# A change to a kernel

A Trainium2 kernel in Tile. Each change is traced through the code before it is run; then its result is given, and at the end why.

## The inputs

From the reference program:

~~~python
kernel_name = 'mk_decoder_preln_d2_seqx_r8_2ca469'
~~~

The reference program's inputs, by name, type and shape:

~~~text
x: float32 [8, 256, 256]
ctx_2048: float32 [8, 64, 256]
mask_BxSx4224_bf0: bool [8, 256, 528]
L0_attn_wq: float32 [256, 256]
L0_attn_bq: float32 [256]
L0_attn_wk: float32 [256, 256]
L0_attn_bk: float32 [256]
L0_attn_wv: float32 [256, 256]
L0_attn_bv: float32 [256]
L0_attn_wo: float32 [256, 256]
L0_attn_bo: float32 [256]
L0_xattn_wq: float32 [256, 256]
L0_xattn_wk: float32 [256, 256]
L0_xattn_wv: float32 [256, 256]
L0_xattn_wo: float32 [256, 256]
L0_ffn_router_weight: float32 [8, 256]
L0_ffn_w_in: float32 [8, 1024, 256]
L0_ffn_w_out: float32 [8, 256, 512]
L0_ffn_bias: float32 [256]
L1_attn_Wq: float32 [16, 256, 16]
L1_attn_bq: float32 [16, 16]
L1_attn_Wk: float32 [4, 256, 16]
L1_attn_bk: float32 [4, 16]
L1_attn_Wv: float32 [4, 256, 16]
L1_attn_bv: float32 [4, 16]
L1_xattn_Wq: float32 [256, 256]
L1_xattn_bq: float32 [256]
L1_xattn_Wkv: float32 [256, 512]
L1_xattn_bkv: float32 [512]
L1_xattn_Wp: float32 [256, 256]
L1_xattn_bp: float32 [256]
L1_ffn_w_router: float32 [256, 16]
L1_ffn_we1: float32 [16, 256, 128]
L1_ffn_we3: float32 [16, 256, 128]
L1_ffn_we2: float32 [16, 128, 256]
L1_ffn_ws1: float32 [256, 512]
L1_ffn_ws3: float32 [256, 512]
L1_ffn_ws2: float32 [512, 256]
~~~

## The kernel

This version passes the check below. Parts that the changes do not touch are left out, as marked.

~~~python
from contextlib import ExitStack
import numpy as np
import concourse.bass as bass
import concourse.tile as tile
from concourse import mybir
from concourse._compat import with_exitstack
from concourse.masks import make_causal_mask, make_identity
F32 = mybir.dt.float32
F32R = mybir.dt.float32r
BF16 = mybir.dt.bfloat16
F16 = mybir.dt.float16
U32 = mybir.dt.uint32
I32 = mybir.dt.int32
U16 = mybir.dt.uint16
U8 = mybir.dt.uint8
AF = mybir.ActivationFunctionType
ALU = mybir.AluOpType
AX = mybir.AxisListType
PSUM = bass.MemoryType.PSUM
DRAM = bass.MemoryType.DRAM
P = 128
B, S, D = 8, 256, 256
M = 64
H, HD = 16, 16
GQ = 4
G = 4
GT = B * S // G
NT = GT // P
BG = B // G
KD = D // P
E0, K0, H0 = 8, 2, 512
E1, K1, H1, HS1 = 16, 4, 128, 512
EPS = 1e-5
MASKED = -1e30
ROUND = 1.5 * 2.0**23
TWO_1024 = float(np.array([1024, 1024], np.float16).view(np.float32)[0])
LN255 = float(np.log(255.0))
LN_UP = float(np.log(16384.0))
PAIRS = ((0, 0), (0, 1), (1, 0))
VP = 3 * HD + 1
@with_exitstack
def decoder(ctx: ExitStack, tc: tile.TileContext, t: dict, out: bass.AP):
    nc = tc.nc
    const = ctx.enter_context(tc.tile_pool(name="const", bufs=1))
    raws = ctx.enter_context(tc.tile_pool(name="weights", bufs=2))
    xp = ctx.enter_context(tc.tile_pool(name="resid", bufs=1))
    shared = ctx.enter_context(tc.tile_pool(name="shared", bufs=2))
    small = ctx.enter_context(tc.tile_pool(name="small", bufs=4))
    dram_rows = ctx.enter_context(tc.tile_pool(name="rows", bufs=1, space=DRAM))
    dram = ctx.enter_context(tc.tile_pool(name="scratch", bufs=2, space=DRAM))
    split_pool = ctx.enter_context(ExitStack())
    ws = [None]
    def open_split(name, bufs):
        ws[0] = split_pool.enter_context(tc.tile_pool(name=f"split_{name}", bufs=bufs))
# ... lines 55 to 57 left out
    def open_psum(phase, name, same=(), **banks):
        of_tag.clear()
        for tag, bufs in banks.items():
            psum[tag] = phase.enter_context(
                tc.tile_pool(name=f"ps_{tag}_{name}", bufs=bufs, space=PSUM)
            )
        of_tag.update({tag: "mm" for tag in same})
    def in_psum(tag, shape, name, dtype=F32):
        tag = of_tag.get(tag, tag)
        return psum[tag].tile(shape, dtype, tag=tag, name=name)
    def bank(tag):
        return psum["sc"].tile([P, 512], F32, tag="sc", name=f"sc_{tag}")
    def turned(shape, name, dtype=F32):
        return in_psum("tp", shape, name, dtype)
    def product(shape, name):
        return in_psum("mm", shape, name)
    flip = [0]
    def evacuate(dst, src):
        flip[0] ^= 1
        if flip[0]:
            nc.vector.tensor_copy(dst, src)
        else:
            nc.scalar.copy(dst, src)
# ... lines 81 to 83 left out
    for g in range(G):
        xg = xp.tile([P, NT, D], F32, tag=f"x{g}", name=f"x{g}")
        nc.sync.dma_start(xg, x_tok[g])
        xs.append(xg)
    def load_rows(dst, src):
        n = src.shape[-1]
        view = dst.rearrange("p (k n) -> p k n", n=n)
        nc.sync.dma_start(view, src.rearrange("(k p) n -> p k n", p=P))
        return view
    def load_row(name, src):
        row = const.tile([P, src.shape[-1]], F32, tag=name, name=name)
        nc.sync.dma_start(row, src.partition_broadcast(P))
        return row
    def load_cols(name, src):
        cols = const.tile(list(src.shape), F32, tag=name, name=name)
        nc.sync.dma_start(cols, src)
        return cols
    def high(dst, src, scale=1.0, bias=None):
        if bias is not None:
            nc.scalar.activation(dst, src, AF.Identity, bias=bias, scale=float(scale))
        elif scale != 1.0:
            nc.scalar.mul(dst, src, float(scale))
        else:
            nc.scalar.copy(dst, src)
    def low(dst, src, h, scale=1.0, bias=None):
        h = h.bitcast(F32)
        if bias is not None:
            assert scale == 1.0
            nc.vector.scalar_tensor_tensor(dst, src, bias, h, ALU.add, ALU.subtract)
        elif scale != 1.0:
            nc.vector.scalar_tensor_tensor(dst, src, float(scale), h, ALU.mult, ALU.subtract)
        else:
            nc.vector.tensor_tensor(dst, src, h, ALU.subtract)
    def load_split(name, src, scale=1.0):
        n = src.shape[-1]
        raw = raws.tile([P, KD, n], F32, tag="raw", name=f"raw_{name}", bufs=2)
        nc.sync.dma_start(raw, src.rearrange("(k p) n -> p k n", p=P))
        h = ws[0].tile([P, KD, n], F32R, tag="ws", name=f"{name}_h")
        l = ws[0].tile([P, KD, n], F32R, tag="ws", name=f"{name}_l")
        high(h, raw, scale)
        low(l, raw, h, scale)
        return h, l
# ... lines 126 to 133 left out
    ident = const.tile([P, P], F32, tag="ident", name="ident")
    make_identity(nc, ident)
    causal = raws.tile([P, P], F32, tag="raw", name="causal", bufs=2)
    make_causal_mask(nc, causal, MASKED)
    ident4 = const.tile([P, 4, P], BF16, tag="ident4", name="ident4")
    nc.gpsimd.tensor_copy(ident4, ident.unsqueeze(1).to_broadcast([P, 4, P]))
    ident_bf = ident4[:, 0]
    causal4 = const.tile([P, 4, P], BF16, tag="causal4", name="causal4")
    nc.gpsimd.tensor_copy(causal4, causal.unsqueeze(1).to_broadcast([P, 4, P]))
    causal_bf = causal4[:, 0]
    ones = const.tile([P, P], BF16, tag="ones", name="ones")
    nc.vector.memset(ones, 1.0)
    earlier = const.tile([P, P], BF16, tag="earlier", name="earlier")
    nc.vector.tensor_scalar(earlier, causal, MASKED / 2, None, ALU.is_le)
    blank = const.tile([P, 2, D + 4], F32, tag="blank", name="blank")
    nc.vector.memset(blank.bitcast(I32), 1 << 20)
    nc.gpsimd.memset(blank[:, :, :D], 0.0)
    minus_half = const.tile([P, NT], F32, tag="minus_half", name="minus_half")
    nc.gpsimd.memset(minus_half, -0.5)
    pos_i = const.tile([P, S], I32, tag="pos_i", name="pos_i")
    nc.gpsimd.iota(pos_i, pattern=[[1, S]], base=0, channel_multiplier=0)
    pos = const.tile([P, S], F32, tag="pos", name="pos")
    nc.vector.tensor_copy(pos, pos_i)
    region = const.tile([P, E1], F32, tag="region", name="region")
    nc.vector.tensor_scalar(region, pos[:, :E1], float(B * S), None, ALU.mult)
    def load_context(pool, name):
        kv = pool.tile([M, B, D], F32, tag="ctx_kv", name=f"ctx_kv_{name}", bufs=1)
        nc.sync.dma_start(kv, t["ctx"].rearrange("b m d -> m b d"))
        ct = pool.tile([P, KD, B * M], F32, tag="ctx_t", name=f"ctx_t_{name}", bufs=1)
        for k in range(KD):
            tp = turned([P, B, M], f"ctx_t_{name}{k}")
            for b in range(B):
                nc.tensor.transpose(tp[:, b, :], kv[:, b, k * P : (k + 1) * P], ident[:M, :M])
            evacuate(ct[:, k, :], tp.rearrange("p b m -> p (b m)"))
        return kv, ct
    def norm_pairs(first, n_tiles, name, rows=None):
        name = f"{name}_{first}"
        g, at = divmod(first, NT)
        xg = xs[g][:, at : at + n_tiles, :]
        stats = small.tile([P, NT, 6], F32, tag="stats", name=f"stats_{name}")
        mv = small.tile([P, NT, 2], F32, tag="mv", name=f"mv_{name}")
        for n in range(n_tiles):
            nc.vector.bn_stats(stats[:, n, :], xg[:, n, :])
            nc.vector.bn_aggr(mv[:, n, :], stats[:, n, :])
        rstd = small.tile([P, NT], F32, tag="rstd", name=f"rstd_{name}")
        some = slice(0, n_tiles)
        nc.gpsimd.tensor_scalar(rstd[:, some], mv[:, some, 1], EPS, None, ALU.add)
        nc.gpsimd.tensor_tensor(rstd[:, some], rstd[:, some], minus_half[:, some], ALU.pow)
        for n in range(0, n_tiles, 2):
            if rows is None:
                xn = shared.tile([P, 2, D], F32, tag="xn", name=f"xn_{name}{n}")
            else:
                xn = rows[:, n : n + 2, :D]
            tp = turned([P, KD, 2, P], f"tpx_{name}{n}")
            for i in range(2):
                nc.vector.tensor_scalar(
                    xn[:, i, :], xg[:, n + i, :], mv[:, n + i, 0:1], rstd[:, n + i : n + i + 1],
                    ALU.subtract, ALU.mult,
                )
                for k in range(KD):
                    nc.tensor.transpose(tp[:, k, i, :], xn[:, i, k * P : (k + 1) * P], ident)
            yield n, tp.rearrange("p k i q -> p k (i q)")
    def normalised2(first, n_tiles, name, pool, bufs=2, rows=None, tag="x"):
        shape = [P, KD, n_tiles * P]
        xh = pool.tile(shape, F32R, tag=f"{tag}h", name=f"xh_{name}{first}", bufs=bufs)
        xl = pool.tile(shape, F32R, tag=f"{tag}l", name=f"xl_{name}{first}", bufs=bufs)
        for n, tp in norm_pairs(first, n_tiles, name, rows):
            cols = slice(n * P, (n + 2) * P)
            high(xh[:, :, cols], tp)
            low(xl[:, :, cols], tp, xh[:, :, cols])
        return xh, xl
    def project2(ps, lhs, rhs, lcols, rcols, ks=range(KD)):
        ks = list(ks)
        for k in ks:
            for i, (a, b) in enumerate(PAIRS):
                nc.tensor.matmul(
                    ps, lhs[a][:, k, lcols], rhs[b][:, k, rcols],
                    start=(k == ks[0] and i == 0), stop=(k == ks[-1] and i == 2),
                )
    def add_row(g, row):
        for n in range(NT):
            nc.gpsimd.tensor_tensor(xs[g][:, n, :], xs[g][:, n, :], row, ALU.add)
    def per_head(ap):
        return ap.unsqueeze(2).to_broadcast([P, H, HD])
    def tile_cols(n):
        return slice(n * P, (n + 1) * P)
    def advance(stream):
        if stream is not None:
            next(stream, None)
    def finish_stream(stream):
        if stream is not None:
            for _ in stream:
                pass
    STACKED = ((0, 0, 0, 1, 1, 2), (0, 1, 2, 0, 1, 0))
    ALIBI_ROW = 6 * HD
    SOON = 200
    RING = 3
    def stacked(st, parts, heads, b, which):
        rows = parts.rearrange("c (d h) s -> (c d) h s", h=heads)
# ... lines 233 to 243 left out
    def split_heads(work, name, g, x2, w2, bias, chunks, rows, q):
        scr = dram.tile([3, chunks * rows, GT], BF16, tag=f"scr_{q}", name=f"scr{q}_{name}{g}")
        for c in range(chunks):
            ps = product([P, GT], f"qk{q}_{name}{g}{c}")
            project2(ps[:rows], w2, x2, slice(c * rows, (c + 1) * rows), slice(None))
            three = work.tile([P, 3, GT], BF16, tag="three", name=f"three{q}_{name}{g}{c}", bufs=2)
            f = work.tile([P, GT], F32, tag="qkf", name=f"qkf{q}_{name}{g}{c}", bufs=2)
# ... lines 251 to 262 left out
    def split_values(work, name, g, x2, w2, row, heads):
        v = work.tile([P, NT, heads, VP], BF16, tag="v3", name=f"v3_{name}{g}", bufs=3)
# ... lines 265 to 267 left out
        for n in range(0, NT, per):
# ... lines 269 to 271 left out
            f = work.tile([P, per, heads, HD], F32, tag="vf", name=f"vf_{name}{g}{n}", bufs=2)
# ... lines 273 to 283 left out
    def attention(name, work, ring, top_row, ahead, kv_head, finish, each_slot=None):
        HU = 4
        NU = H // HU
        qk, values, nms, es, ets, os = {}, {}, {}, {}, {}, {}
        def prepare(g):
            x = yield from ahead(g, qk)
            values[g] = x
        def load(s):
            g, b = divmod(s, BG)
            while g not in qk:
                wanted[0] = max(wanted[0], g)
                next(every)
            scr_q, scr_k, k_heads = qk[g]
            stacked(ring[s % RING][0], scr_q, H, b, 0)
            stacked(ring[s % RING][1], scr_k, k_heads, b, 1)
        def maxima(s, c):
            tag = f"{name}{s}{c}"
            qst, kst = ring[s % RING]
            if c == 0:
                nms[s] = work.tile([P, 2, H], F32, tag="nm", name=f"nm_{tag}", bufs=3)
            nm = nms[s]
            def head(ps, h, qi, first):
                nc.tensor.matmul(
                    ps, qst[:top_row, h, qi * P : (qi + 1) * P],
                    kst[:top_row, kv_head(h), : (qi + 1) * P], start=first, stop=False,
                )
# ... lines 310 to 323 left out
        def shift(s):
            tag = f"{name}{s}"
            nm = nms.pop(s)
            parts = work.tile([P, 2, 2, H], BF16, tag="nmp", name=f"nmp_{tag}", bufs=2)
# ... lines 328 to 336 left out
            rows = work.tile([2 * H, 2, P], BF16, tag="nmr", name=f"nmr_{tag}", bufs=2)
# ... lines 338 to 341 left out
        def weights(s, c):
            tag = f"{name}{s}{c}"
            qst, kst = ring[s % RING]
            e = work.tile([P, 3, 512], F32, tag="e", name=f"e_{tag}", bufs=2)
            def head(ps, h, ki, first):
                nc.tensor.matmul(
                    ps, kst[: top_row + 2, kv_head(h), ki * P : (ki + 1) * P],
                    qst[: top_row + 2, h, ki * P :], start=first, stop=False,
                )
# ... lines 351 to 363 left out
            et = work.tile([P, 2, 3, 512], F16, tag="et", name=f"et_{tag}", bufs=3)
# ... lines 365 to 368 left out
        def outputs(s, c):
# ... lines 370 to 386 left out
            if c == 0:
                os[s] = work.tile([P, 2, H, HD], F32, tag="o", name=f"o_{tag}", bufs=2)
            a = work.tile([P, 2, HU, VP], F32, tag="avs", name=f"avs_{tag}", bufs=2)
            nc.scalar.copy(a, av)
            rz = small.tile([P, 2, HU], F32, tag="rz8", name=f"rz_{tag}")
# ... lines 392 to 399 left out
        def all_prepared():
            for g in range(G):
                while wanted[0] < g:
                    yield
                yield from prepare(g)
# ... lines 405 to 408 left out
        LAG = NU + 2
        AHEAD = 3
        def of(i):
            return units[i] if 0 <= i < len(units) else None
# ... lines 413 to 432 left out
    def turned_parts(name, o):
        flat = o.rearrange("p h d -> p (h d)")
        tp = turned([P, KD, P], f"tpo_{name}")
        for k in range(KD):
            nc.tensor.transpose(tp[:, k, :], flat[:, tile_cols(k)], ident)
        ot = [
            shared.tile([P, KD, P], F32R, tag=f"ot{i}", name=f"ot{i}_{name}") for i in range(2)
        ]
        high(ot[0], tp)
        low(ot[1], tp, ot[0])
        return ot
    T = B * S
    TS = 2 * P
    RW = D + 4
    class Moe:
        def __init__(self, name, experts, k):
            self.name, self.experts, self.k = name, experts, k
            self.steps = (T * k + experts * (TS - 1)) // TS
            spare = (self.steps - T * k // TS) * TS
            self.rows = -(-(experts * T + spare) // 512) * 512
            self.x = dram_rows.tile([self.rows, RW], F32, tag=f"x_{name}", name=f"x_{name}")
            self.y = dram_rows.tile([T * k, D], F32, tag=f"y_{name}", name=f"y_{name}")
            self.blank = []
            self.stream = self.fill()
            self.scattered = []
            self.gathered = []
        def fill(self):
            flat = self.x.rearrange("(n p r i) w -> n p r (i w)", p=P, r=2, i=2)
            src = blank.rearrange("p i w -> p (i w)").unsqueeze(1).to_broadcast([P, 2, 2 * RW])
            for n in range(self.rows // 512):
                yield nc.sync.dma_start(flat[n], src)
    def fill(m, pieces, since):
        for _ in range(pieces):
            if r := next(m.stream, None):
                after(r, [since])
    def after(instruction, others):
        for o in others:
            tc.add_manual_dep(
                instruction.ins, o.ins.name,
                mybir.DependencyInfo(mybir.DependencyClass.Sync, mybir.DependencyReason.DATA),
                reason="rows in DRAM",
            )
    def scatter(group, members, dst, rows, src, limit):
        r = nc.gpsimd.indirect_dma_start(
            out=dst, out_offset=bass.IndirectOffsetOnAxis(ap=rows, axis=0),
            in_=src, in_offset=None, bounds_check=limit - 1, oob_is_err=False,
        )
        tc.declare_no_dep(r.ins, group=group, reason="each row has one writer")
        tc.add_to_no_dep_group(group, r.ins)
        members.append(r)
        return r
    moe0, moe1 = Moe("f0", E0, K0), Moe("f1", E1, K1)
    NS = S // P
    class Router:
        def __init__(self, m, pool, weights, bufs, each=None):
            self.m, self.pool, self.weights = m, pool, weights
            self.bufs, self.each = bufs, each
            self.top = const.tile([P, T // P, 8], F32, tag="top", name=f"top_{m.name}")
            self.cum = None
            k = m.k
            self.dest = pool.tile(
                [P, T // P, k], I32, tag=f"dest_{m.name}", name=f"dest_{m.name}", bufs=1
            )
            nc.gpsimd.iota(
                self.dest, pattern=[[P * k, T // P], [-1, k]], base=k - 1, channel_multiplier=k
            )
        def sequence(self, s):
            m, pool = self.m, self.pool
            e, k, tag = m.experts, m.k, f"{m.name}_{s}"
            rows = pool.tile([P, NS, RW], F32, tag="rows", name=f"rows_{tag}", bufs=self.bufs)
            x2 = normalised2(s * NS, NS, f"r{m.name}", pool, 1, rows, "rx")
# ... lines 504 to 506 left out
            yield
            lg = in_psum("rt", [P, NS, e], f"r_{tag}")
            for n in range(NS):
                project2(lg[:, n, :], x2, self.weights, tile_cols(n), slice(None))
            logits = small.tile([P, NS, e], F32, tag=f"logits{e}", name=f"logits_{tag}")
            nc.vector.tensor_copy(logits, lg)
            yield
            index = small.tile([P, NS, 8], U32, tag="index", name=f"index_{tag}")
# ... lines 515 to 518 left out
            at = small.tile([P, NS, k], F32, tag=f"at{k}", name=f"at_{tag}")
            nc.vector.tensor_copy(at, index[:, :, :k])
            hot = pool.tile([P, NS, k, e], F32, tag="hot", name=f"hot_{tag}")
# ... lines 522 to 527 left out
            sent = pool.tile([P, NS, e], BF16, tag="sent", name=f"sent_{tag}")
            with nc.allow_low_precision("small whole numbers"):
                nc.vector.tensor_reduce(sent, hot.rearrange("p n k e -> p n e k"), AX.X, ALU.add)
            cum = pool.tile([P, NS + 1, e], BF16, tag="cum", name=f"cum_{tag}")
# ... lines 532 to 547 left out
            place = pool.tile([P, NS, e], F32, tag="place", name=f"place_{tag}")
# ... lines 549 to 554 left out
            slot = pool.tile([P, NS, k], F32, tag="slot", name=f"slot_{tag}")
            nc.vector.tensor_reduce(slot, hot, AX.X, ALU.add)
            slot_i = pool.tile([P, NS, k], I32, tag="slot_i", name=f"slot_i_{tag}")
# ... lines 558 to 565 left out
            if self.each:
                self.each(s, x2)
        def gates(self, scale):
            k, name = self.m.k, self.m.name
            shape = [P, T // P, k]
            w = const.tile(shape, F32, tag=f"w_{name}", name=f"w_{name}")
            nc.vector.tensor_tensor(
                w, self.top[:, :, :k], self.top[:, :, 0:1].to_broadcast(shape), ALU.subtract
            )
            nc.scalar.activation(w, w, AF.Exp)
            z = const.tile([P, T // P, 1], F32, tag=f"z_{name}", name=f"z_{name}")
            nc.vector.tensor_reduce(z.rearrange("p n o -> p (n o)"), w, AX.X, ALU.add)
            nc.vector.reciprocal(z, z)
            if scale != 1.0:
                nc.vector.tensor_scalar(z, z, scale, None, ALU.mult)
            nc.vector.tensor_tensor(w, w, z.to_broadcast(shape), ALU.mult)
            return w
    def steps_of(router, pool):
# ... lines 584 to 587 left out
        full = pool.tile([1, e], F32, tag="full", name=f"full_{m.name}", bufs=1)
        nc.vector.tensor_scalar(full, total[:1], TS / 2 - 0.5, 1.0 / TS, ALU.add, ALU.mult)
        nc.vector.tensor_scalar(full, full, ROUND, ROUND, ALU.add, ALU.subtract)
        until = [pool.tile([1, e], F32, tag=f"until{i}", name=f"until{i}_{m.name}", bufs=1) for i in range(2)]
# ... lines 592 to 600 left out
        past = pool.tile([1, n, e], F32, tag="past", name=f"past_{m.name}", bufs=1)
        shape = [1, n, e]
# ... lines 603 to 606 left out
        which = pool.tile([1, n], F32, tag="which", name=f"which_{m.name}", bufs=1)
        nc.vector.tensor_reduce(which, past, AX.X, ALU.add)
        nc.vector.tensor_tensor(past, past, full.unsqueeze(1).to_broadcast(shape), ALU.mult)
        first = pool.tile([1, n], F32, tag="first", name=f"first_{m.name}", bufs=1)
# ... lines 611 to 614 left out
        table = const.tile([1, 2, n], I32, tag=f"table_{m.name}", name=f"table_{m.name}")
# ... lines 616 to 619 left out
    def experts(m, pool, table, weights, chunks, deep, each_step=None):
        cols = weights.shape[-1]
        n_in = chunks * P
        for s in range(m.steps):
# ... lines 624 to 632 left out
            xr = pool.tile([P, 2, RW], F32, tag="xr", name=f"xr_{tag}", bufs=3)
# ... lines 634 to 639 left out
            to = pool.tile([P, 2], I32, tag="to", name=f"to_{tag}", bufs=6)
            nc.vector.tensor_reduce(to, xr[:, :, D:].bitcast(I32), AX.X, ALU.min)
            raw = pool.tile([P, cols], F32, tag="wraw", name=f"wraw_{tag}", bufs=deep)
            nc.sync.dma_start(raw, weights[bass.ds(which, 1)].rearrange("o p n -> (o p) n"))
            w2 = [pool.tile([P, cols], F32R, tag=f"w{i}", name=f"w{i}_{tag}", bufs=deep) for i in range(2)]
# ... lines 645 to 654 left out
            x2 = [pool.tile([P, KD, TS], F32R, tag=f"xt{i}", name=f"xt{i}_{tag}", bufs=deep) for i in range(2)]
# ... lines 656 to 658 left out
            h2 = [pool.tile([P, chunks, TS], F32R, tag=f"ht{i}", name=f"ht{i}_{tag}", bufs=deep) for i in range(2)]
            per = min(2, chunks)
            for c in range(0, chunks, per):
                pair = [psum[a].tile([P, per, TS], F32, tag=a, name=f"{a}_{tag}{c}") for a in ("ha", "hb")]
# ... lines 663 to 672 left out
            ys = pool.tile([P, 2, D], F32, tag="ys", name=f"ys_{tag}", bufs=2)
# ... lines 674 to 681 left out
    def gated2(dst, pair, pool, name):
        shape = list(pair[0].shape)
        sil = pool.tile(shape, F32, tag="sil", name=f"sil_{name}")
        nc.scalar.activation(sil, pair[0], AF.Silu)
        nc.vector.tensor_tensor(sil, sil, pair[1], ALU.mult)
        high(dst[0], sil)
        low(dst[1], sil, dst[0])
    def combine(m, pool, gates, bufs, last=None):
        for s in range(B):
            y = pool.tile([P, NS, m.k, D], F32, tag="rows", name=f"yc_{m.name}{s}", bufs=bufs)
# ... lines 692 to 696 left out
            for i in range(NS):
                g, n = divmod(s * NS + i, NT)
                for j in range(m.k):
                    nc.vector.scalar_tensor_tensor(
                        xs[g][:, n, :], y[:, i, j, :], gates[:, s * NS + i, j : j + 1], xs[g][:, n, :],
                        ALU.mult, ALU.add,
                    )
                if last:
                    last(g, n)
    def load_router(name, src, e):
        raw = const.tile([P, KD, e], F32, tag=f"{name}_raw", name=f"{name}_raw")
        nc.sync.dma_start(raw, src.rearrange("(k p) e -> p k e", p=P))
        r = [const.tile([P, KD, e], F32R, tag=f"{name}{i}", name=f"{name}{i}") for i in range(2)]
        high(r[0], raw)
        low(r[1], raw, r[0])
        return r
    r0 = load_router("r0", t["l0_router"], E0)
    r1 = load_router("r1", t["l1_router"], E1)
    shared_rows = dram_rows.tile([2, B, P, KD * S], F32, tag="shared_x", name="shared_x")
    def shared_x(s, x2):
        for i in range(2):
            nc.sync.dma_start(
                shared_rows[i, s], x2[i].rearrange("p k t -> p (k t)").bitcast(F32)
            )
    l0_bq4 = const.tile([P, KD], F32, tag="l0_bq4", name="l0_bq4")
    nc.vector.tensor_scalar(l0_bq4, l0_bq, 0.25, None, ALU.mult)
    def attention_ring(pool, k_heads, top_row):
        ring = []
        for i in range(RING):
            st = []
            for name, heads in (("qst", H), ("kst", k_heads)):
                st.append(pool.tile([P, heads, S], BF16, tag=f"{name}{i}", name=f"{name}{i}", bufs=1))
            nc.gpsimd.dma_start(st[1][top_row : top_row + 2], t["ones"][:, :k_heads])
            ring.append(st)
        return ring
    with ExitStack() as phase:
        pool = phase.enter_context(tc.tile_pool(name="a0", bufs=2))
# ... lines 734 to 738 left out
        def ahead0(g, qk):
            x2 = normalised2(g * NT, NT, "a0", pool, 1)
            add_row(g, l0_bo)
            yield
            scr_q = yield from split_heads(pool, "a0", g, x2, l0_wq, l0_bq4, KD, P, 1)
            scr_k = yield from split_heads(pool, "a0", g, x2, l0_wk, l0_bk, KD, P, 0)
            qk[g] = scr_q, scr_k, H
            return (yield from split_values(pool, "a0", g, x2, l0_wv, l0_bv, H))
        def finish0(s, qi, o):
            g, n = divmod(2 * s + qi, NT)
            ps = product([P, D], f"wo0_{s}{qi}")
            project2(ps, turned_parts(f"a0{s}{qi}", o), l0_wo, slice(None), slice(None))
            nc.vector.tensor_tensor(xs[g][:, n, :], ps, xs[g][:, n, :], ALU.add)
# ... lines 752 to 757 left out
    ctx_parts = [dram_rows.tile([D, B * M], F32, tag=f"ctx{i}", name=f"ctx_part{i}") for i in range(2)]
    with ExitStack() as phase:
        keep = phase.enter_context(tc.tile_pool(name="x0_keep", bufs=1))
        open_psum(phase, "x0", sc=3, tp=2, mm=2, rt=1)
        SK = S + M
        ctx_th, ctx_tl = (
            keep.tile([P, KD, B * M], F32R, tag=f"ctx_t{i}", name=f"ctx_t{i}") for i in "hl"
        )
        ctx_kvs = [keep.tile([M, B, D], F32R, tag=f"ctx_kv{i}", name=f"ctx_kv{i}") for i in range(2)]
        with tc.tile_pool(name="x0_first", bufs=1) as pool:
# ... lines 768 to 774 left out
        pool = phase.enter_context(tc.tile_pool(name="x0", bufs=2))
        router0 = Router(moe0, pool, r0, 2)
        def two_parts(shape, tag, name):
            return [pool.tile(shape, F32R, tag=f"{tag}{i}", name=f"{name}_{i}") for i in range(2)]
        def split2(dst, src, at):
            high(at(dst[0]), src)
            low(at(dst[1]), src, at(dst[0]))
# ... lines 782 to 809 left out
        def first(s):
# ... lines 811 to 813 left out
            nm = small.tile([P, 2], F32, tag="nm", name=f"nm_{tag}")
            e = pool.tile([P, 2, SK], F32, tag="ex", name=f"e_{tag}")
            z = small.tile([P, 2], F32, tag="z", name=f"z_{tag}")
# ... lines 817 to 830 left out
            rz = small.tile([P, 2], F32, tag="rz2", name=f"rz_{tag}")
# ... lines 832 to 872 left out
        def all_prepared():
            for g in range(G):
                ready[g] = yield from ahead_x0(g)
        STEPS = 9
        every = all_prepared()
        for _ in range(STEPS + 1):
# ... lines 879 to 898 left out
    with ExitStack() as phase:
        pool = phase.enter_context(tc.tile_pool(name="f0", bufs=2))
        open_psum(phase, "f0", tp=2, mm=2, ha=2, hb=2)
        bias0 = load_row("bias0", t["l0_ffn_bias"])
        def each_step(s, at):
            fill(moe1, 2, at)
            if s < T // P:
                g, n = divmod(s, NT)
                after(nc.gpsimd.tensor_tensor(xs[g][:, n], xs[g][:, n], bias0, ALU.add), [at])
# ... lines 908 to 918 left out
    NM = B * M // P
    HALF = H // 2
    TH = 4
    x1_stack = ctx.enter_context(ExitStack())
    keep = x1_stack.enter_context(tc.tile_pool(name="x1_keep", bufs=1))
    asks = x1_stack.enter_context(tc.tile_pool(name="x1_queries", bufs=2))
    y_wq = load_split("y_wq", t["l1x_wq"], 0.25)
    y_wk = load_split("y_wk", t["l1x_wkv"][:, :D])
    y_wv = load_split("y_wv", t["l1x_wkv"][:, D:])
    y_bk = load_row("y_bk", t["l1x_bkv"][:D])
    y_bv = load_cols("y_bv", t["l1x_bv"])
    y_bq = load_row("y_bq", t["l1x_bq"])
    y_bp = load_row("y_bp", t["l1x_bp"])
    nc.vector.tensor_scalar(y_bq, y_bq, 0.25, None, ALU.mult)
    vy = keep.tile([P, NM, H, 2, HD], BF16, tag="vy", name="vy")
    off = keep.tile([P, P], F32R, tag="off", name="off")
    vsum = keep.tile([P, H * 2 * HD], F32R, tag="vsum", name="vsum")
    y_wp = [ws[0].tile([P, KD, D], F32R, tag="ws", name=f"y_wp{i}") for i in range(2)]
    scr_k = dram_rows.tile([2 * D, B * M], F32, tag="scr_k", name="scr_k")
    scr_q = {}
    def scale_and_inverse(amax, shape, name):
        s = small.tile(shape, F32, tag="qs", name=f"qs_{name}")
        nc.vector.tensor_scalar(s, amax, 1.0 / 127.0, 1e-8, ALU.mult, ALU.max)
        rs = small.tile(shape, F32, tag="qrs", name=f"qrs_{name}")
        nc.vector.reciprocal(rs, s)
        return s, rs
    def quantised_rows(scr, cols, name, ps_of, bias, sign=1.0):
        y = asks.tile([P, D], F32, tag="y", name=f"y_{name}")
        nc.vector.tensor_tensor(y, ps_of(), bias, ALU.add)
        yh = y.rearrange("p (h d) -> p h d", d=HD)
        amax = small.tile([P, H], F32, tag="amax", name=f"amax_{name}")
        nc.vector.tensor_reduce(amax, yh, AX.X, ALU.max, apply_absolute_value=True)
        s, rs = scale_and_inverse(amax, [P, H], name)
        yield
        nc.gpsimd.tensor_tensor(yh, yh, per_head(rs), ALU.mult)
        nc.vector.tensor_scalar(y, y, ROUND, ROUND, ALU.add, ALU.subtract)
        nc.gpsimd.tensor_tensor(yh, yh, per_head(s), ALU.mult)
        yield
        tp = turned([P, KD, P], f"tpy_{name}")
        for k in range(KD):
            nc.tensor.transpose(tp[:, k, :], y[:, tile_cols(k)], ident)
        two = asks.tile([P, 2, KD, P], F32R, tag="xtwo", name=f"two_{name}")
        high(two[:, 0], tp, sign)
        low(two[:, 1], tp, two[:, 0], sign)
        nc.sync.dma_start(
            scr[:, cols].rearrange("(m p) t -> p m t", p=P),
            two.rearrange("p c k t -> p (c k) t").bitcast(F32),
        )
        yield
    def load_stack(dst, scr, parts):
        for c, part in enumerate(parts):
            nc.sync.dma_start(
                dst[c * HD : (c + 1) * HD].bitcast(F32),
                scr[part * D : (part + 1) * D].rearrange("(h d) t -> d h t", d=HD),
            )
    def contexts(pool):
        ctx2 = [pool.tile([P, KD, B * M], F32R, tag=f"ctx{i}", name=f"x1ctx{i}") for i in range(2)]
        for i in range(2):
            nc.sync.dma_start(ctx2[i].bitcast(F32), ctx_parts[i].rearrange("(k p) t -> p k t", p=P))
        for n in range(NM):
            def keys(n=n):
                ps = product([P, D], f"ky{n}")
                project2(ps, ctx2, y_wk, tile_cols(n), slice(None))
                return ps
            yield from quantised_rows(scr_k, tile_cols(n), f"k{n}", keys, y_bk, -1.0)
        wp_raw = raws.tile([P, KD, D], F32, tag="raw", name="raw_wp", bufs=2)
        nc.sync.dma_start(wp_raw, t["l1x_wp"].rearrange("(k p) n -> p k n", p=P))
        for c in range(KD):
            ps = product([P, B * M], f"vy{c}")
            project2(ps, y_wv, ctx2, tile_cols(c), slice(None))
            yv = pool.tile([P, B * M], F32, tag="yv", name=f"yv{c}")
            nc.scalar.activation(yv, ps, AF.Identity, bias=y_bv[:, c : c + 1])
            amax = small.tile([P, 1], F32, tag="amaxv", name=f"amaxv{c}")
# ... lines 992 to 997 left out
            upper = pool.tile([P, B * M], F32, tag="upper", name=f"upper{c}")
            nc.vector.tensor_scalar(upper, yv, 1.0 / 16, ROUND, ALU.mult, ALU.add)
            parts = pool.tile([P, 2, B * M], BF16, tag="vparts", name=f"vparts{c}")
# ... lines 1001 to 1015 left out
        ps = product([P, H * 2 * HD], "vsum")
# ... lines 1017 to 1025 left out
    def queries():
        for s in range(B):
            while attended[0] <= s:
                yield
            x2 = normalised2(s * NS, NS, "x1", asks, 1)
            for i in range(NS):
                g, n = divmod(s * NS + i, NT)
                nc.gpsimd.tensor_tensor(xs[g][:, n], xs[g][:, n], y_bp, ALU.add)
            yield
            for i in range(NS):
                tn = s * NS + i
                def ps_of(i=i, tn=tn):
                    ps = product([P, D], f"q_{tn}")
                    project2(ps, x2, y_wq, tile_cols(i), slice(None))
                    return ps
                scr_q[tn] = dram.tile([2 * D, P], F32, tag="scr_xq", name=f"scr_xq{tn}", bufs=16)
                yield from quantised_rows(scr_q[tn], slice(None), f"q{tn}", ps_of, y_bq)
                asked[0] = tn + 1
    asking = queries()
    with ExitStack() as phase:
        pool = phase.enter_context(tc.tile_pool(name="a1", bufs=2))
        open_psum(phase, "a1", sc=4, tp=2, mm=2)
        ring = attention_ring(pool, GQ, ALIBI_ROW)
        def ahead1(g, qk):
            x2 = normalised2(g * NT, NT, "a1", pool, 1)
            yield
            scr_q = yield from split_heads(pool, "a1", g, x2, l1_wq, l1_bq, KD, P, 1)
            scr_k = yield from split_heads(pool, "a1", g, x2, l1_wk, l1_bk, 1, GQ * HD, 0)
            qk[g] = scr_q, scr_k, GQ
            return (yield from split_values(pool, "a1", g, x2, l1_wv, l1_bv, GQ))
        first = phase.enter_context(tc.tile_pool(name="x1_first", bufs=1))
        preparing = contexts(first)
        def each_slot(at):
            advance(preparing)
            if asked[0] < 2 * NS:
                advance(asking)
        def finish1(s, qi, o):
            g, n = divmod(2 * s + qi, NT)
            nc.gpsimd.tensor_tensor(
                xs[g][:, n, :], xs[g][:, n, :], o.rearrange("p h d -> p (h d)"), ALU.add
            )
            if qi:
                attended[0] = s + 1
# ... lines 1069 to 1072 left out
    with ExitStack() as phase:
        pool = phase.enter_context(tc.tile_pool(name="x1", bufs=2))
        open_psum(phase, "x1", same=("tp", "rt"), sc=5, mm=2, av=1)
        kst = pool.tile([P, H, B * M], F32R, tag="xkst", name="xkst", bufs=1)
# ... lines 1077 to 1081 left out
        for i in range(2):
            tl = pool.tile([P, H, P], F32R, tag=f"xqst{i}", name=f"xqst{i}", bufs=1)
# ... lines 1084 to 1087 left out
        for i in range(4):
            tl = pool.tile([P, TH, B * M], F16, tag=f"e16{i}", name=f"e16{i}", bufs=1)
# ... lines 1090 to 1093 left out
        def load_queries(tn):
            while asked[0] <= tn:
                next(asking)
            load_stack(qsts[tn % 2], scr_q.pop(tn), (0, 0, 1))
        n_heads = G * NT * H
        LAG = 14
        e_of, t_of, z_of, av_of, later = {}, {}, {}, {}, []
        def weights_of(hi):
# ... lines 1102 to 1106 left out
            sc = psum["sc"].tile([P, B * M], F32, tag="sc", name=f"sc_x1{hi}")
# ... lines 1108 to 1110 left out
            if j == 0:
                e_of[chunk] = steps16[chunk % 4]
                if h == 0:
                    z_of[tn] = small.tile([P, H], F32, tag="zx", name=f"z_x1{tn}")
            nm = small.tile([P, 1], F32, tag="nmx", name=f"nm_x1{hi}", bufs=8)
            unused = pool.tile([P, B * M], BF16, tag="unused", name=f"unused_x1{hi}", bufs=3)
# ... lines 1117 to 1121 left out
            if j == TH - 1:
                t_of[chunk] = pool.tile([P, TH * NM, P], F16, tag="eT", name=f"eT{chunk}", bufs=4)
# ... lines 1124 to 1126 left out
        def product_of(hi):
            tn, h = divmod(hi, H)
            chunk, j = divmod(hi, TH)
            if h == 0:
                av_of[tn] = psum["av"].tile([P, H, 2, HD], F32, tag="av", name=f"av_x1{tn}")
# ... lines 1132 to 1142 left out
        def finish1(tn):
            rz = small.tile([P, H], F32, tag="rz", name=f"rz_x1{tn}")
            nc.vector.reciprocal(rz, z_of.pop(tn))
            a = pool.tile([P, H, 2, HD], F32, tag="avx", name=f"a_x1{tn}")
            nc.scalar.copy(a, av_of.pop(tn))
            o = pool.tile([P, H, HD], F32, tag="o", name=f"o_x1{tn}")
            nc.gpsimd.tensor_tensor(o, a[:, :, 0], a[:, :, 1], ALU.add)
            nc.gpsimd.tensor_tensor(o, o, per_head(rz), ALU.mult)
            done[tn] = o
        def finish2(tn):
            done[tn] = turned_parts(f"x1{tn}", done[tn])
        def finish3(tn):
            g, n = divmod(tn, NT)
            ps = product([P, D], f"wp_x1{tn}")
            project2(ps, done.pop(tn), y_wp, slice(None), slice(None))
            nc.vector.tensor_tensor(xs[g][:, n, :], ps, xs[g][:, n, :], ALU.add)
            s, last = divmod(tn, NS)
            if last:
                routes.append(router1.sequence(s))
# ... lines 1162 to 1180 left out
    with ExitStack() as phase:
        pool = phase.enter_context(tc.tile_pool(name="f1", bufs=2))
        open_psum(phase, "f1", tp=2, mm=1, ha=2, hb=2, rt=1)
        shared_w = []
        for name, src in (("ws1", t["l1_ws1"]), ("ws3", t["l1_ws3"]), ("ws2", t["l1_ws2"])):
            n = src.shape[-1]
            k = src.shape[0] // P
            raw = pool.tile([P, k, n], F32, tag="wsraw", name=f"raw_{name}", bufs=1)
            nc.sync.dma_start(raw, src.rearrange("(k p) n -> p k n", p=P))
            two = [
                pool.tile([P, k, n], F32R, tag=f"{name}{i}", name=f"{name}{i}", bufs=1)
                for i in range(2)
            ]
            high(two[0], raw)
            low(two[1], raw, two[0])
            shared_w.append(two)
        ws1, ws3, ws2 = shared_w
        def shared_expert(s):
            x2 = [pool.tile([P, KD, S], F32R, tag=f"sx{i}", name=f"sx{i}_{s}") for i in range(2)]
            for i in range(2):
                nc.sync.dma_start(
                    x2[i].rearrange("p k t -> p (k t)").bitcast(F32), shared_rows[i, s]
                )
            h2 = [
                pool.tile([P, HS1 // P, S], F32R, tag=f"sh{i}", name=f"sh{i}_{s}", bufs=2)
                for i in range(2)
            ]
            per = 2
            for c in range(0, HS1 // P, per):
                pair = [
                    psum[a].tile([P, per, S], F32, tag=a, name=f"{a}_s1{s}{c}") for a in ("ha", "hb")
                ]
                for a, w in enumerate((ws1, ws3)):
                    for i in range(per):
                        project2(pair[a][:, i], w, x2, tile_cols(c + i), slice(None))
                gated2([a[:, c : c + per] for a in h2], pair, pool, f"s1{s}{c}")
            for i in range(NS):
                g, n = divmod(s * NS + i, NT)
                y = product([P, D], f"ys_s1{g}{n}")
                project2(y, h2, ws2, tile_cols(i), slice(None), range(HS1 // P))
                nc.vector.scalar_tensor_tensor(
                    xs[g][:, n, :], y, 1.0 / (K1 + 1.0), xs[g][:, n, :], ALU.mult, ALU.add
                )
# ... lines 1224 to 1226 left out
        def each_step(s, at):
            if s % 8 == 7 and s // 8 < 5:
                shared_expert(2 + s // 8)
# ... lines 1230 to 1235 left out
def _by_dim(w):
    return w.reshape(w.shape[0], -1, HD).transpose(0, 2, 1).reshape(w.shape[0], -1)
def _cols(v):
    return v.reshape(-1, P).T
def _packed(*weights):
    return np.concatenate(
        [
            w.reshape(w.shape[0], -1, P, w.shape[2]).transpose(0, 2, 1, 3).reshape(w.shape[0], P, -1)
            for w in weights
        ],
        2,
    )
def _alibi():
    start = 2.0 ** (-8.0 / H)
    left = np.array([start * start**h for h in range(H)], np.float32)
    ones, place = np.ones((H, S), np.float32), np.tile(np.arange(S, dtype=np.float32), (H, 1))
    slope = []
    for _ in range(3):
        whole, exponent = np.frexp(left)
        slope.append(np.ldexp(np.round(whole * 2.0**8), exponent - 8).astype(np.float32))
        left = left - slope[-1]
    slope = [s[:, None] * ones for s in slope]
    return np.stack([np.stack([*slope, *[place] * 3]), np.stack([*[place] * 3, *[-s for s in slope]])])
def _laid_out(i):
    def heads(w):
        return w.transpose(1, 0, 2).reshape(D, -1)
# ... lines 1262 to 1304 left out
def kernel(**inputs):
# ... lines 1306 to 1309 left out
    for name, a in _laid_out({k: np.asarray(v) for k, v in inputs.items()}).items():
        arrays[f"in_{name}"] = np.ascontiguousarray(a)
        args[name] = nc.dram_tensor(
            f"in_{name}", a.shape, mybir.dt.from_np(a.dtype), kind="ExternalInput"
        ).ap()
    out = nc.dram_tensor("out", (B, S, D), F32, kind="ExternalOutput").ap()
# ... lines 1316 to 1320 left out
~~~

## The check

Each version is built for the chip and then run in the instruction-level simulator with its race detector on. The run must end, and the outputs must be finite and agree with the reference within bounds. A version can fail by a data race, a semaphore race, a deadlock, NaN or inf, wrong values, a read of memory that it has not written, or a refusal by the build. The simulator fills memory that was never written with NaN and refuses most reads of bytes that still belong to an earlier tile. Tile gives a tile its slot at its first write; tiles of one tag take their slots in the order in which the code first writes them, while other ready work may be reordered; a deadlock over slots is found when the kernel is built.

## Change 1, to the kernel above

~~~diff
--- before.py
+++ after.py
@@ -143,6 +143,8 @@
     causal_bf = causal4[:, 0]
     ones = const.tile([P, P], BF16, tag="ones", name="ones")
     nc.vector.memset(ones, 1.0)
+    one_row = const.tile([1, P], F32R, tag="one_row", name="one_row")
+    nc.vector.memset(one_row.bitcast(F32), 1.0)
     earlier = const.tile([P, P], BF16, tag="earlier", name="earlier")
     nc.vector.tensor_scalar(earlier, causal, MASKED / 2, None, ALU.is_le)
     blank = const.tile([P, 2, D + 4], F32, tag="blank", name="blank")
@@ -166,7 +168,7 @@
                 nc.tensor.transpose(tp[:, b, :], kv[:, b, k * P : (k + 1) * P], ident[:M, :M])
             evacuate(ct[:, k, :], tp.rearrange("p b m -> p (b m)"))
         return kv, ct
-    def norm_pairs(first, n_tiles, name, rows=None):
+    def norm_pairs(first, n_tiles, name, rows=None, on_pool=False):
         name = f"{name}_{first}"
         g, at = divmod(first, NT)
         xg = xs[g][:, at : at + n_tiles, :]
@@ -179,6 +181,10 @@
         some = slice(0, n_tiles)
         nc.gpsimd.tensor_scalar(rstd[:, some], mv[:, some, 1], EPS, None, ALU.add)
         nc.gpsimd.tensor_tensor(rstd[:, some], rstd[:, some], minus_half[:, some], ALU.pow)
+        if on_pool:
+            shift = small.tile([P, NT], F32, tag="nshift", name=f"nshift_{name}")
+            nc.gpsimd.tensor_tensor(shift[:, some], mv[:, some, 0], rstd[:, some], ALU.mult)
+            nc.gpsimd.tensor_scalar(shift[:, some], shift[:, some], -1.0, None, ALU.mult)
         for n in range(0, n_tiles, 2):
             if rows is None:
                 xn = shared.tile([P, 2, D], F32, tag="xn", name=f"xn_{name}{n}")
@@ -186,29 +192,39 @@
                 xn = rows[:, n : n + 2, :D]
             tp = turned([P, KD, 2, P], f"tpx_{name}{n}")
             for i in range(2):
-                nc.vector.tensor_scalar(
-                    xn[:, i, :], xg[:, n + i, :], mv[:, n + i, 0:1], rstd[:, n + i : n + i + 1],
-                    ALU.subtract, ALU.mult,
-                )
+                col = slice(n + i, n + i + 1)
+                if on_pool:
+                    nc.gpsimd.tensor_scalar(
+                        xn[:, i, :], xg[:, n + i, :], rstd[:, col], shift[:, col],
+                        ALU.mult, ALU.add,
+                    )
+                else:
+                    nc.vector.tensor_scalar(
+                        xn[:, i, :], xg[:, n + i, :], mv[:, col, 0], rstd[:, col],
+                        ALU.subtract, ALU.mult,
+                    )
                 for k in range(KD):
                     nc.tensor.transpose(tp[:, k, i, :], xn[:, i, k * P : (k + 1) * P], ident)
             yield n, tp.rearrange("p k i q -> p k (i q)")
-    def normalised2(first, n_tiles, name, pool, bufs=2, rows=None, tag="x"):
+    def normalised2(first, n_tiles, name, pool, bufs=2, on_pool=False):
         shape = [P, KD, n_tiles * P]
-        xh = pool.tile(shape, F32R, tag=f"{tag}h", name=f"xh_{name}{first}", bufs=bufs)
-        xl = pool.tile(shape, F32R, tag=f"{tag}l", name=f"xl_{name}{first}", bufs=bufs)
-        for n, tp in norm_pairs(first, n_tiles, name, rows):
+        xh = pool.tile(shape, F32R, tag="xh", name=f"xh_{name}{first}", bufs=bufs)
+        xl = pool.tile(shape, F32R, tag="xl", name=f"xl_{name}{first}", bufs=bufs)
+        for n, tp in norm_pairs(first, n_tiles, name, None, on_pool):
             cols = slice(n * P, (n + 2) * P)
             high(xh[:, :, cols], tp)
             low(xl[:, :, cols], tp, xh[:, :, cols])
         return xh, xl
-    def project2(ps, lhs, rhs, lcols, rcols, ks=range(KD)):
+    def project2(ps, lhs, rhs, lcols, rcols, ks=range(KD), row=None):
         ks = list(ks)
+        for i in range(2 if row else 0):
+            nc.tensor.matmul(ps, one_row, row[i], start=(i == 0), stop=False)
         for k in ks:
             for i, (a, b) in enumerate(PAIRS):
                 nc.tensor.matmul(
                     ps, lhs[a][:, k, lcols], rhs[b][:, k, rcols],
-                    start=(k == ks[0] and i == 0), stop=(k == ks[-1] and i == 2),
+                    start=(not row and k == ks[0] and i == 0),
+                    stop=(k == ks[-1] and i == 2),
                 )
     def add_row(g, row):
         for n in range(NT):
@@ -500,14 +516,20 @@
             m, pool = self.m, self.pool
             e, k, tag = m.experts, m.k, f"{m.name}_{s}"
             rows = pool.tile([P, NS, RW], F32, tag="rows", name=f"rows_{tag}", bufs=self.bufs)
-            x2 = normalised2(s * NS, NS, f"r{m.name}", pool, 1, rows, "rx")
+            xt = pool.tile([P, KD, S], F32, tag="rxt", name=f"rxt_{tag}", bufs=1)
+            for _, tp in norm_pairs(s * NS, NS, f"r{m.name}", rows, True):
+                nc.scalar.copy(xt, tp)
             nc.gpsimd.tensor_copy(
                 rows[:, :, D : D + k].bitcast(I32), self.dest[:, s * NS : (s + 1) * NS]
             )
             yield
             lg = in_psum("rt", [P, NS, e], f"r_{tag}")
             for n in range(NS):
-                project2(lg[:, n, :], x2, self.weights, tile_cols(n), slice(None))
+                for k in range(KD):
+                    nc.tensor.matmul(
+                        lg[:, n, :], xt[:, k, tile_cols(n)], self.weights[:, k, :],
+                        start=(n == 0 and k == 0), stop=(n == NS - 1 and k == KD - 1),
+                    )
             logits = small.tile([P, NS, e], F32, tag=f"logits{e}", name=f"logits_{tag}")
             nc.vector.tensor_copy(logits, lg)
             yield
@@ -564,7 +586,7 @@
                     )
                     yield
             if self.each:
-                self.each(s, x2)
+                self.each(s, xt)
         def gates(self, scale):
             k, name = self.m.k, self.m.name
             shape = [P, T // P, k]
@@ -704,20 +726,14 @@
                 if last:
                     last(g, n)
     def load_router(name, src, e):
-        raw = const.tile([P, KD, e], F32, tag=f"{name}_raw", name=f"{name}_raw")
-        nc.sync.dma_start(raw, src.rearrange("(k p) e -> p k e", p=P))
-        r = [const.tile([P, KD, e], F32R, tag=f"{name}{i}", name=f"{name}{i}") for i in range(2)]
-        high(r[0], raw)
-        low(r[1], raw, r[0])
+        r = const.tile([P, KD, e], F32, tag=name, name=name)
+        nc.sync.dma_start(r, src.rearrange("(k p) e -> p k e", p=P))
         return r
     r0 = load_router("r0", t["l0_router"], E0)
     r1 = load_router("r1", t["l1_router"], E1)
-    shared_rows = dram_rows.tile([2, B, P, KD * S], F32, tag="shared_x", name="shared_x")
-    def shared_x(s, x2):
-        for i in range(2):
-            nc.sync.dma_start(
-                shared_rows[i, s], x2[i].rearrange("p k t -> p (k t)").bitcast(F32)
-            )
+    shared_rows = dram_rows.tile([B, P, KD * S], F32, tag="shared_x", name="shared_x")
+    def shared_x(s, xt):
+        nc.sync.dma_start(shared_rows[s], xt.rearrange("p k t -> p (k t)"))
     l0_bq4 = const.tile([P, KD], F32, tag="l0_bq4", name="l0_bq4")
     nc.vector.tensor_scalar(l0_bq4, l0_bq, 0.25, None, ALU.mult)
     def attention_ring(pool, k_heads, top_row):
@@ -925,11 +941,17 @@
     y_wq = load_split("y_wq", t["l1x_wq"], 0.25)
     y_wk = load_split("y_wk", t["l1x_wkv"][:, :D])
     y_wv = load_split("y_wv", t["l1x_wkv"][:, D:])
-    y_bk = load_row("y_bk", t["l1x_bkv"][:D])
+    def load_row2(name, src, scale=1.0):
+        raw = keep.tile([1, D], F32, tag=f"{name}_raw", name=f"{name}_raw")
+        nc.sync.dma_start(raw, src.unsqueeze(0))
+        two = [keep.tile([1, D], F32R, tag=f"{name}{i}", name=f"{name}{i}") for i in range(2)]
+        high(two[0], raw, scale)
+        low(two[1], raw, two[0], scale)
+        return two
+    y_bk = load_row2("y_bk", t["l1x_bkv"][:D])
     y_bv = load_cols("y_bv", t["l1x_bv"])
-    y_bq = load_row("y_bq", t["l1x_bq"])
+    y_bq = load_row2("y_bq", t["l1x_bq"], 0.25)
     y_bp = load_row("y_bp", t["l1x_bp"])
-    nc.vector.tensor_scalar(y_bq, y_bq, 0.25, None, ALU.mult)
     vy = keep.tile([P, NM, H, 2, HD], BF16, tag="vy", name="vy")
     off = keep.tile([P, P], F32R, tag="off", name="off")
     vsum = keep.tile([P, H * 2 * HD], F32R, tag="vsum", name="vsum")
@@ -942,9 +964,9 @@
         rs = small.tile(shape, F32, tag="qrs", name=f"qrs_{name}")
         nc.vector.reciprocal(rs, s)
         return s, rs
-    def quantised_rows(scr, cols, name, ps_of, bias, sign=1.0):
+    def quantised_rows(scr, cols, name, ps_of, sign=1.0):
         y = asks.tile([P, D], F32, tag="y", name=f"y_{name}")
-        nc.vector.tensor_tensor(y, ps_of(), bias, ALU.add)
+        nc.scalar.copy(y, ps_of())
         yh = y.rearrange("p (h d) -> p h d", d=HD)
         amax = small.tile([P, H], F32, tag="amax", name=f"amax_{name}")
         nc.vector.tensor_reduce(amax, yh, AX.X, ALU.max, apply_absolute_value=True)
@@ -978,9 +1000,9 @@
         for n in range(NM):
             def keys(n=n):
                 ps = product([P, D], f"ky{n}")
-                project2(ps, ctx2, y_wk, tile_cols(n), slice(None))
+                project2(ps, ctx2, y_wk, tile_cols(n), slice(None), row=y_bk)
                 return ps
-            yield from quantised_rows(scr_k, tile_cols(n), f"k{n}", keys, y_bk, -1.0)
+            yield from quantised_rows(scr_k, tile_cols(n), f"k{n}", keys, -1.0)
         wp_raw = raws.tile([P, KD, D], F32, tag="raw", name="raw_wp", bufs=2)
         nc.sync.dma_start(wp_raw, t["l1x_wp"].rearrange("(k p) n -> p k n", p=P))
         for c in range(KD):
@@ -1027,7 +1049,7 @@
         for s in range(B):
             while attended[0] <= s:
                 yield
-            x2 = normalised2(s * NS, NS, "x1", asks, 1)
+            x2 = normalised2(s * NS, NS, "x1", asks, 1, True)
             for i in range(NS):
                 g, n = divmod(s * NS + i, NT)
                 nc.gpsimd.tensor_tensor(xs[g][:, n], xs[g][:, n], y_bp, ALU.add)
@@ -1036,10 +1058,10 @@
                 tn = s * NS + i
                 def ps_of(i=i, tn=tn):
                     ps = product([P, D], f"q_{tn}")
-                    project2(ps, x2, y_wq, tile_cols(i), slice(None))
+                    project2(ps, x2, y_wq, tile_cols(i), slice(None), row=y_bq)
                     return ps
                 scr_q[tn] = dram.tile([2 * D, P], F32, tag="scr_xq", name=f"scr_xq{tn}", bufs=16)
-                yield from quantised_rows(scr_q[tn], slice(None), f"q{tn}", ps_of, y_bq)
+                yield from quantised_rows(scr_q[tn], slice(None), f"q{tn}", ps_of)
                 asked[0] = tn + 1
     asking = queries()
     with ExitStack() as phase:
@@ -1197,10 +1219,10 @@
         ws1, ws3, ws2 = shared_w
         def shared_expert(s):
             x2 = [pool.tile([P, KD, S], F32R, tag=f"sx{i}", name=f"sx{i}_{s}") for i in range(2)]
-            for i in range(2):
-                nc.sync.dma_start(
-                    x2[i].rearrange("p k t -> p (k t)").bitcast(F32), shared_rows[i, s]
-                )
+            xt = pool.tile([P, KD, S], F32, tag="sxt", name=f"sxt_{s}")
+            nc.sync.dma_start(xt.rearrange("p k t -> p (k t)"), shared_rows[s])
+            high(x2[0], xt)
+            low(x2[1], xt, x2[0])
             h2 = [
                 pool.tile([P, HS1 // P, S], F32R, tag=f"sh{i}", name=f"sh{i}_{s}", bufs=2)
                 for i in range(2)
~~~

### Trace

1. Inventory, in diff order.
   - `one_row`: new const tile [1,128] F32R, set by a VectorE memset.
   - `norm_pairs`: an `on_pool` path with tag `nshift` [P,4] in `small`; xn is then made on GpSimd.
   - `normalised2`: loses `rows` and `tag`, gains `on_pool`.
   - `project2`: optional `row`, two K=1 matmuls in front.
   - `Router.sequence`: one F32 tile `xt` [P,2,256], tag `rxt`, bufs 1; fp32 logits matmuls in a new nest `for n` / `for k in range(KD)`.
   - `self.each(s, xt)`; `load_router` returns one F32 tile; `shared_rows` becomes [B,P,512].
   - `load_row2` for y_bk and y_bq in `keep`; `quantised_rows` drops `bias` and copies on ScalarE.
   - `keys` and `ps_of` pass `row`; `queries` uses `on_pool`; `shared_expert` loads `sxt` and splits it.

2. Is `one_row` legal and written? The memset covers all 128 elements through the F32 view and comes before every use. lhsT is [1,128] and rhs is [1,256], so the output is [128,256], which matches `product([P, D])` and takes 1 KiB of a bank. All operands start at partition 0, and `row[i]` is F32R like `one_row`. Nothing fails here.

3. `project2` with a row: i=0 has start=True and i=1 False; then six products follow with start=False because `not row` is False. The last has stop=True. That is one `first_mm` and seven accumulations. Without a row, `not row` is True and start is as before. The list `row` is non-empty, so its truth value is sound. The sum is x·w + high + low of the bias, scaled 0.25 for y_bq. The old code scaled both weight and bias by 0.25, so the values agree.

4. `on_pool`: shift = -(mean·rstd), then x·rstd + shift = (x-mean)·rstd. `mv[:, some, 0]` is [P,n], and `rstd[:, col]` is a [P,1] scalar, as `mv[:, col, 0]` is in the other branch. Everything is in SBUF, so the Trainium skill's PSUM page, which bars GpSimd from PSUM, is respected. Can Q7 cores see stale bytes? That hazard needs a read of another core's partitions, and these instructions stay within each partition. Tile also supplies the semaphores. In `queries` the y_bp add overwrites xs after xn has read it, and the tile dependency orders the two.

5. `xt`: NS=2, so `norm_pairs` yields once with tp as [P,2,256], the shape of xt. The copy fills it all. `self.each` reads [P,512] into `shared_rows[s]`, also [P,512]. `shared_expert` reads back the same layout and splits it. The slot pattern of bufs 1 matches the old `rx` tiles, whose last reader was also `self.each`.

6. PSUM bits for `lg`: [P,2,e] takes 64 or 128 bytes. start is True only at n=0, k=0 and clears the bank. At n=1, k=0 the columns are different and their bits are clear, so the matmul overwrites; k=1 adds. All four matmuls are fp32 on both sides. The Trainium skill's PSUM rule about `first_mm` only on the first matmul of a bank, with disjoint columns, is exactly met.

7. What does the new nest do to names? The generator opens with `e, k, tag = m.experts, m.k, f"{m.name}_{s}"`. For moe0 k=2; for moe1 k=4. The copy into `rows[:, :, D : D + k]` precedes the nest and uses the right k. Then `for k in range(KD)` rebinds the same local. After n=0 it is 1, after n=1 it is 1. It is a plain for statement, not a comprehension, so k stays 1. Does a later line restore it? The printed lines after it do not.

8. Run the rest with k=1. `at` is [P,2,1], tag `at1`; `index[:, :, :k]` is one column; `hot` is [P,2,1,e]; `sent` sums over a k axis of one; `slot` and `slot_i` are [P,2,1]. These shapes agree with each other, so the printed lines do not force a refusal. The scatter loop is partly left out, but `slot_i` holds one destination per token. For moe0, 2048 assignments have places where 4096 are needed; for moe1, 2048 of 8192.

9. Does the rest of the kernel use the same reduced count? `Moe` has `self.y` of `[T * k, D]`, 4096 rows for moe0. `combine` loads y of [P,NS,m.k,D] and adds every `j in range(m.k)`. `gates` takes `self.m.k` again. Each token's row carries its y numbers t·k+k-1-j, one per choice, so one scattered row per token can name only one of its two y rows. The other 2048 rows of `y_f0` have no writer, and `combine` reads them. Memory never written holds NaN.

10. Do the step counts meet anything earlier? steps for moe0 = (4096+2040)//256 = 23; the spare allows 23-16 = 7 steps, and rows = ceil((16384+1792)/512)·512 = 18432. The spare assumes at least 16 full steps. Now 2048 rows are counted, so the rounded counts sum to between 8 and 15, leaving 8 to 15 steps beyond the experts' regions. From row 16384, 8 steps fit. With a typical sum near 12, about 11 would be left, whose last begins at row 18944, past 18432. The lines of `steps_of` that form `first` are partly left out, so a clamp cannot be excluded. If the spare is used as its size suggests, this out-of-bounds read comes before `combine`.

11. Remaining places. `load_router` tags `r0` and `r1` are distinct, written by DMA, and used as `self.weights[:, k, :]`. `load_row2` tags are distinct, and `keep` exists before the calls. `sxt` adds 4 KiB, the `keep` rows 6 KiB; the `rx` pair, 4 KiB, becomes 2 KiB of `rxt`, and two const rows go. The total cannot be formed from the printed lines.

12. Weighing. The arithmetic, PSUM flags and pool path hold. The rebinding of `k` is certain on every schedule and input: the router dispatches one choice, while `Moe`, `gates` and `combine` expect m.k. What is met first is a read of DRAM beyond the spare rows in the expert steps, or in any case `combine` reading rows of `y_f0` that nobody wrote. The forecast is a read of unwritten or out-of-bounds memory; NaN as the reported symptom is the nearest alternative.

Verdict before the run: it reads memory that it has not written, or goes out of bounds (chance of passing: 3 in 100).

### Result

The version read memory that it had not written, or went out of bounds.

~~~text
OOBError: RegAP byte_offset=19169280 out of bounds for memref x_f0_148 with byte size max_offset=19169280
~~~

## Trying a fix

Steps 7 and 10 of the trace found this fault. The byte offset 19169280 equals max_offset and is 18432 rows of 260 F32 values, 1040 bytes each: an access to `x_f0` reached the first row past the end. The router must keep k = m.k after the logits.

~~~diff
--- before.py
+++ after.py
@@ -526,8 +526,8 @@
             lg = in_psum("rt", [P, NS, e], f"r_{tag}")
             for n in range(NS):
-                for k in range(KD):
+                for kt in range(KD):
                     nc.tensor.matmul(
-                        lg[:, n, :], xt[:, k, tile_cols(n)], self.weights[:, k, :],
-                        start=(n == 0 and k == 0), stop=(n == NS - 1 and k == KD - 1),
+                        lg[:, n, :], xt[:, kt, tile_cols(n)], self.weights[:, kt, :],
+                        start=(n == 0 and kt == 0), stop=(n == NS - 1 and kt == KD - 1),
                     )
             logits = small.tile([P, NS, e], F32, tag=f"logits{e}", name=f"logits_{tag}")
~~~

With the loop name `kt`, `k` stays 2 for moe0 and 4 for moe1, so the counts again match `Moe`, `gates` and `combine`, and the steps fit the spare rows. The matmuls and their flags are unchanged. `at`, `hot` and `slot` return to their earlier sizes, which adds some SBUF beside `sxt` and the `keep` rows. A space refusal or a second fault in the later phases, which the first run did not reach, is the remaining risk. Chance of passing: 87 in 100.

The patched version passed the check.

The run confirms that `k` holding `m.k` past the logits is enough; the patched version was not run on a chip. It does not isolate the access that began at row 18432, one past the last row 18431, and the forecast that the steps fit the spare rows guesses at left-out lines of `steps_of`. The patch cures the fault, adds no order and gives up nothing of the change; no printed line shows another place to mend.

## Why change 1 failed

The deciding rule is Python scoping: a `for` statement rebinds a function's local and leaves it at its last value. Before the change, `project2` looped in its own scope, so `Router.sequence` kept its `k`. A chip would be harmed too: the program itself loses one of two choices per token in moe0 and three of four in moe1. Chip behaviour at the out-of-bounds offset is not run.

The trace in hindsight. The forecast was right. Step 7 decided it, and step 10 gave the arithmetic that fits the message. Step 5 is false in "whose last reader was also `self.each`": `Router(moe0, pool, r0, 2)` passes no `each`, so for moe0 the last readers of the old `rx` tiles were the logits products. Steps 8 to 10 leaned on left-out lines of the scatter and `steps_of`, and "near 12" in step 10 was a guess. The result settles the doubt about a clamp: none kept the offset inside. The NaN path through unwritten rows of `y_f0` in step 9 was not reached.

To carry over. When a change inlines a helper's loop into a function, check every new loop variable against locals that later lines still read, then compare the sizes derived from that local with those fixed elsewhere, here `m.k` in `Moe` and `combine`.
